# A change to a kernel

A Trainium2 kernel in raw Bass. Each change is traced through the code before it is run; then its result is given, and at the end why.

## The inputs

From the reference program:

~~~python
kernel_name = 'mk_adaln_attn_ffn_d1_seqx_r4_608ff7'
~~~

The reference program's inputs, by name, type and shape:

~~~text
x: float32 [64, 64, 512]
itok_B_0_7: int32 [64]
itok_B_0_6: int32 [64]
L0_cond_weights: float32 [8, 64, 64]
L0_attn_Wq: float32 [512, 2048]
L0_attn_Wk: float32 [512, 2048]
L0_attn_Wv: float32 [512, 2048]
L0_attn_Wb: float32 [512, 16]
L0_attn_bb: float32 [16]
L0_attn_Wg: float32 [512, 2048]
L0_attn_Wo: float32 [2048, 512]
L0_attn_qconv_w: float32 [2048, 4]
L0_attn_qconv_b: float32 [2048]
L0_attn_kconv_w: float32 [2048, 4]
L0_attn_kconv_b: float32 [2048]
L0_attn_qn_w: float32 [128]
L0_attn_qn_b: float32 [128]
L0_attn_kn_w: float32 [128]
L0_attn_kn_b: float32 [128]
L0_cond2_W: float32 [512, 512]
L0_cond2_A: float32 [8, 16, 512]
L0_cond2_Bm: float32 [8, 512, 16]
L0_cond2_scalings: float32 [8]
L0_ffn_weight: float32 [512, 512]
L0_ffn_bias: float32 [512]
~~~

## The kernel

This version passes the check below. Parts that the changes do not touch are left out, as marked.

~~~python
from contextlib import ExitStack
import concourse.bass as bass
from concourse import mybir
F32 = mybir.dt.float32
F32R = mybir.dt.float32r
BF16 = mybir.dt.bfloat16
I32 = mybir.dt.int32
ALU = mybir.AluOpType
ACT = mybir.ActivationFunctionType
AX = mybir.AxisListType
P = 128
LN_EPS = 1e-5
FFN_EPS = 1e-8
QB = 127.0
ROUND = 1.5 * 2.0**23
SPLIT_ORDER = [("o", 0), ("o", 1), ("o", 2), ("o", 3), ("q", 1), ("k", 1), ("g", 1), ("v", 0), ("v", 1),
               ("q", 2), ("k", 2), ("g", 2), ("v", 2), ("v", 3), ("q", 3), ("k", 3), ("g", 3),
               ("q", 0), ("k", 0), ("g", 0)]
FIRST_BLOCKS = [("v", 0), ("v", 1), ("v", 2), ("v", 3), ("q", 0), ("k", 0), ("g", 0)]
RAW_SLOTS = 2
def adaln_attn_ffn(nc, x, subjects, adapters, cond_w, Wq, Wk, Wv, Wb, bb, Wg, Wo, qconv_w, qconv_b,
                   kconv_w, kconv_b, qn_w, qn_b, kn_w, kn_b, W2, A2, B2, scalings, ffn_w, ffn_b, out):
    B, L, D = x.shape
    H = Wb.shape[1]
    DK = Wq.shape[1] // H
    KC = D // P
    TOK = B * L
    GROUP = 1024
    HALF = 512
    GROUPS = TOK // GROUP
    TILES = GROUP // P
    HT = HALF // P
    ROWS = GROUP // L
    HROWS = HALF // L
    SET = 4
    SETS = H // SET
    UNITS = SET * 2
    BLOCKS = len(SPLIT_ORDER)
    NFIRST = len(FIRST_BLOCKS)
    GBLOCKS = SETS * BLOCKS + KC
    NAD, RANK = A2.shape[0], A2.shape[1]
    assert DK == P and D == 512 and NAD * RANK == P and H % SET == 0 and L == 64 and D == SET * P
    x_rows = x.rearrange("b l d -> (b l) d").rearrange("(g i p) d -> g i p d", p=P, i=TILES)
# ... lines 44 to 47 left out
    wo_rows = Wo.rearrange("(s j p) d -> s j p d", s=SETS, j=SET)
    keep_rows = nc.dram_tensor("keep_rows", [H, TOK], F32).ap()
    w2t_rows = nc.dram_tensor("w2t_rows", [D, D], F32).ap()
    lora_parts = nc.dram_tensor("lora_parts", [4, P, D], F32).ap()
    gamma_row = nc.dram_tensor("gamma_row", [D], F32).ap()
    with ExitStack() as ctx:
        def sb(name, shape, dt=F32):
            return ctx.enter_context(nc.sbuf_tensor(name, shape, dt))
        def bank(name):
            return ctx.enter_context(nc.psum_tensor(name, [P, 512], F32))
        def sem(name):
            return ctx.enter_context(nc.semaphore(name))
        ht_hi, ht_lo = sb("ht_hi", [P, KC, GROUP], F32R), sb("ht_lo", [P, KC, GROUP], F32R)
        v = sb("v", [P, TILES, D])
        og_hi, og_lo = sb("og_hi", [P, SET, GROUP], F32R), sb("og_lo", [P, SET, GROUP], F32R)
        acc = sb("acc", [P, TILES, D])
        w_hi = {n: sb(f"w{n}_hi", [P, KC, P], F32R) for n in "qkg"}
        w_lo = {n: sb(f"w{n}_lo", [P, KC, P], F32R) for n in "qkg"}
        w_hi["v"], w_lo["v"] = sb("wv_hi", [P, KC, D], F32R), sb("wv_lo", [P, KC, D], F32R)
        w_hi["o"], w_lo["o"] = sb("wo_hi", [P, SET, D], F32R), sb("wo_lo", [P, SET, D], F32R)
        raw = sb("raw", [P, RAW_SLOTS, D])
        wb_hi, wb_lo = sb("wb_hi", [P, KC, P], F32R), sb("wb_lo", [P, KC, P], F32R)
        tern = sb("tern", [P, KC, D], BF16)
# ... lines 71 to 102 left out
        SETUP_LOADS = 2 * KC + 1 + KC + 4 * SETS + 4 + 1 + 1 + 2
        SETUP_DVE = 33
# ... lines 105 to 111 left out
        h_banks = [pj["q"], pj["k"], cen["q"], cen["k"]]
        names = """passed setup_in wb_in gamma_out lora_out lora_in rows_in w2t_out setup_pool setup_dve setup_act setup_pe setup_ev
            x_in cond_in acc_in keep_out raw_in0 raw_in1
            keep_in0 keep_in1 out_done0 out_done1
            conv_ready w_hi_done w_split aff_q aff_k sqlo_q sqlo_k bias_added out_ready
            ht_mm ht_hi_done ht_lo_done z_mm beta_done keep_done beta_t beta_tok_done
            proj_q proj_k proj_g cen_q cen_k var_q var_k scores pv v_mm o_mm
# ... lines 119 to 123 left out
        S = {n: sem(n) for n in names}
        RAISED = {
# ... lines 126 to 132 left out
        def of_set(name, g, s, n, k):
            return (g * SETS + s) * n + (k + begins_at.get(name, 0))
        def of_group(name, g, n, k):
            return g * n + (k + begins_at.get(name, 0))
        def raise_own(eng, who):
            for name in RAISED[who]:
                eng.sem_inc(S[name], 1)
        def block_no(g, s, c):
            return g * GBLOCKS + s * BLOCKS + NFIRST + c
        def slot_loads(g, s, c):
            assert GBLOCKS % RAW_SLOTS == 0 and BLOCKS % RAW_SLOTS == 0
            return (g * (GBLOCKS // RAW_SLOTS) + s * (BLOCKS // RAW_SLOTS) + (NFIRST + c) // RAW_SLOTS + 1) * 16
        def split_parts(name, j):
            if name in "qkg":
                return w_hi[name][:], w_lo[name][:]
            return w_hi[name][:, j, :], w_lo[name][:, j, :]
        def raw_slot(name, no):
            t = raw[:, no % RAW_SLOTS, :]
            return t.rearrange("p (k c) -> p k c", k=KC) if name in "qkg" else t
        def set_src(name, j, s):
            if name in "qkg":
                return w_heads[name][s, j]
            return wv_parts[s, j] if name == "v" else wo_rows[s, j]
        def passed(eng):
            eng.sem_inc(S["passed"], 1)
        def rows8(ap):
            return ap.rearrange("p (b t) -> p b t", t=L)
# ... lines 160 to 162 left out
        def _(sp):
# ... lines 164 to 199 left out
            for i, t in enumerate((sq_hi["q"], sq_lo["q"], sq_hi["k"], sq_lo["k"])):
                sp.dma_start(lora_parts[i], t[:].bitcast(F32)).then_inc(S["lora_out"], 16)
            sp.wait_ge(S["lora_out"], 64)
            for c, (name, j) in enumerate(FIRST_BLOCKS):
                if c >= RAW_SLOTS:
                    sp.wait_ge(S["w_split"], c - RAW_SLOTS + 1)
                sp.dma_start(raw_slot(name, c), set_src(name, j, 0)).then_inc(S[f"raw_in{c % RAW_SLOTS}"], 16)
            with sp.Fori(0, GROUPS) as g:
                sp.wait_ge(S["pv"], of_set("pv", g, 0, UNITS, 0))
                for i in range(TILES):
                    sp.dma_start(v[:, i, :], x_rows[g, i]).then_inc(S["x_in"], 16)
                sp.wait_ge(S["ht_mm"], of_group("ht_mm", g, TILES, 0))
                for b in range(ROWS):
                    subj = sp.value_load(subj_row[0:1, bass.ds(g * ROWS + b, 1)], min_val=0, max_val=cond_w.shape[0] - 1)
                    at = L * (b % 2)
                    sp.dma_start(cond_pair[at:at + L, b // 2, at:at + L], cond_w[subj]).then_inc(S["cond_in"], 16)
                sp.wait_ge(S["bias_added"], of_group("bias_added", g, TILES, 0))
                for i in range(TILES):
                    sp.dma_start(acc[:, i, :], x_rows[g, i]).then_inc(S["acc_in"], 16)
                for u in range(2):
                    sp.wait_ge(S["keep_done"], of_group("keep_done", g, 4, 2 * u + 2))
                    sp.dma_start(keep_rows[:, bass.ds(g * GROUP + u * HALF, HALF)], r["qk"[u]][0:H, :]
                                 ).then_inc(S["keep_out"], 16)
                with sp.Fori(0, SETS) as s:
                    nxt = (s + 1) % SETS
                    def load_keep(n):
                        sp.wait_ge(S["scanned"], of_set("scanned", g, s, UNITS, max(n - 1, 0)))
                        if n == 0:
                            sp.wait_ge(S["ffn_mm"], of_group("ffn_mm", g, TILES, 0))
                            sp.wait_ge(S["keep_out"], of_group("keep_out", g, 32, 32))
                        row = keep_rows[bass.ds(s * SET + n // 2, 1), bass.ds(g * GROUP + (n % 2) * HALF, HALF)]
                        sp.dma_start(keep[:, n % 2, :], row.broadcast_to([P, HALF])).then_inc(S[f"keep_in{n % 2}"], 16)
                    load_keep(0)
                    load_keep(1)
                    for c, (name, j) in enumerate(SPLIT_ORDER):
                        for n in {9: (2,), 11: (3,), 14: (4,), 16: (5,), 18: (6,), 19: (7,)}.get(c, ()):
                            load_keep(n)
                        ahead = name == "v" or j == 0 and name in "qkg"
                        sp.wait_ge(S["w_split"], block_no(g, s, c - RAW_SLOTS + 1))
                        sp.dma_start(raw_slot(name, NFIRST + c), set_src(name, j, nxt if ahead else s)
                                     ).then_inc(S[f"raw_in{(NFIRST + c) % RAW_SLOTS}"], 16)
                for c in range(KC):
                    sp.wait_ge(S["w_split"], block_no(g, SETS, c - RAW_SLOTS + 1))
                    sp.dma_start(raw_slot("o", NFIRST + c), w2t_rows[c * P:(c + 1) * P, :]
                                 ).then_inc(S[f"raw_in{(NFIRST + c) % RAW_SLOTS}"], 16)
                for i, t in enumerate((sq_hi["q"], sq_lo["q"], sq_hi["k"], sq_lo["k"])):
                    n = "qk"[i // 2]
                    sp.wait_ge(S[f"var_{n}"], of_set(f"var_{n}", g, SETS, UNITS, 0))
                    sp.dma_start(t[:].bitcast(F32), lora_parts[i]).then_inc(S["lora_in"], 16)
                for n, (t, row) in {"q": (gamma_b, gamma_row), "k": (bias_b, ffn_b)}.items():
                    sp.wait_ge(S[f"n_{n}"], of_set(f"n_{n}", g, SETS, UNITS, 0))
                    sp.dma_start(t[:], row.rearrange("(o d) -> o d", o=1).broadcast_to([P, D])).then_inc(S["rows_in"], 16)
                for i in range(TILES):
                    sp.wait_ge(S["bias_added"], of_group("bias_added", g, TILES, i + 1))
                    sp.dma_start(out_rows[g, i], gt[i % 2][:]).then_inc(S[f"out_done{i % 2}"], 16)
            for i in range(2):
                sp.wait_ge(S[f"out_done{i}"], 16 * GROUPS * TILES // 2)
        @block.gpsimd
        def _(pool):
# ... lines 259 to 275 left out
            def split(name, j, no_done, slot_no, landed):
                hi, lo = split_parts(name, j)
                src = raw_slot(name, slot_no)
                pool.wait_ge(S[f"raw_in{slot_no % RAW_SLOTS}"], landed)
                passed(pool)
                nc.gpsimd.tensor_scalar(hi, src, 1.0, 0.0, ALU.mult, ALU.add).then_inc(S["w_hi_done"], 1)
                pool.wait_ge(S["w_hi_done"], no_done)
                nc.gpsimd.tensor_tensor(lo, src, hi.bitcast(F32), ALU.subtract).then_inc(S["w_split"], 1)
            for c, (name, j) in enumerate(FIRST_BLOCKS):
                split(name, j, c + 1, c, (c // RAW_SLOTS + 1) * 16)
            with pool.Fori(0, GROUPS) as g:
                with pool.Fori(0, SETS) as s:
                    pool.wait_ge(S["tap_q"], of_set("tap_q", g, s, UNITS * 3, 0))
                    pool.wait_ge(S["tap_k"], of_set("tap_k", g, s, UNITS * 3, 0))
# ... lines 290 to 293 left out
                    def split_next(first, last):
                        for c in range(first, last):
                            name, j = SPLIT_ORDER[c]
                            if name == "o":
                                pool.wait_ge(S["o_mm"], of_set("o_mm", g, s, TILES, 0))
                                pool.wait_ge(S["h_mm"], of_group("h_mm", g, TILES, 0))
                            elif name == "v":
                                pool.wait_ge(S["v_mm"], of_set("v_mm", g, s, TILES, TILES))
                            else:
                                used = 2 * j if j else UNITS
                                pool.wait_ge(S[f"proj_{name}"], of_set(f"proj_{name}", g, s, UNITS, used))
                            split(name, j, block_no(g, s, c + 1), NFIRST + c, slot_loads(g, s, c))
                    def scale_centred(n):
                        for x_ in "qk":
                            pool.wait_ge(S[f"rs_{x_}"], of_set(f"rs_{x_}", g, s, UNITS, n + 1))
                            nc.gpsimd.tensor_tensor(c_[x_][:], c_[x_][:], r[x_][:], ALU.mult).then_inc(S[f"rc_{x_}"], 1)
                    def affine(n):
                        for x_ in "qk":
                            pool.wait_ge(S[f"n_{x_}"], of_set(f"n_{x_}", g, s, UNITS, n + 1))
                            passed(pool)
                            nc.gpsimd.tensor_scalar(r[x_][:], r[x_][:], ln[x_][:, 2:3], ln[x_][:, 1:2],
                                                    ALU.mult, ALU.add).then_inc(S[f"aff_{x_}"], 1)
                    def silu_hi(x_, n):
                        pool.wait_ge(S[f"silu_{x_}"], of_set(f"silu_{x_}", g, s, UNITS, n + 1))
                        passed(pool)
                        nc.gpsimd.tensor_scalar(s_hi[x_][:], y[x_][:], 1.0, 0.0, ALU.mult, ALU.add
                                                ).then_inc(S[f"shi_{x_}"], 1)
                    def gated_lo(n):
                        pool.wait_ge(S["oghi_done"], of_set("oghi_done", g, s, UNITS, n + 1))
                        cols = slice((n % 2) * HALF, (n % 2 + 1) * HALF)
                        nc.gpsimd.tensor_tensor(og_lo[:, n // 2, cols], gt[n % 3][:], og_hi[:, n // 2, cols].bitcast(F32),
                                                ALU.subtract).then_inc(S["oglo_done"], 1)
                    def square_lo(x_, n):
                        pool.wait_ge(S[f"sqhi_{x_}"], of_set(f"sqhi_{x_}", g, s, UNITS, n + 1))
                        pool.wait_ge(S[f"sq_{x_}"], of_set(f"sq_{x_}", g, s, UNITS, n + 1))
                        nc.gpsimd.tensor_tensor(sq_lo[x_][:], y[x_][:], sq_hi[x_][:].bitcast(F32), ALU.subtract
                                                ).then_inc(S[f"sqlo_{x_}"], 1)
                    early = {0: (0, 2), 1: (2, 6), 2: (7, 9), 3: (9, 11), 4: (12, 14), 5: (14, 16), 7: (17, 19)}
                    late = {1: (6, 7), 3: (11, 12), 5: (16, 17), 7: (19, 20)}
                    for n in range(UNITS):
                        if n > 1:
                            affine(n - 2)
                        if n in early:
                            split_next(*early[n])
                        silu_hi("q", n)
                        silu_hi("k", n)
                        if n > 1:
                            gated_lo(n - 2)
                        if n in late:
                            split_next(*late[n])
                        if n:
                            scale_centred(n - 1)
# ... lines 346 to 349 left out
                    scale_centred(UNITS - 1)
                    affine(UNITS - 1)
                    gated_lo(UNITS - 1)
                for c in range(KC):
                    pool.wait_ge(S["o_mm"], of_set("o_mm", g, SETS, TILES, 0))
                    split("o", c, block_no(g, SETS, c + 1), NFIRST + c, slot_loads(g, SETS, c))
                for i in range(TILES):
                    pool.wait_ge(S["scaled"], of_group("scaled", g, TILES, i + 1))
                    t = gt[i % 2]
                    nc.gpsimd.tensor_tensor(t[:], t[:], bias_b[:], ALU.add).then_inc(S["out_ready"], 1)
                    pool.wait_ge(S["out_ready"], of_group("out_ready", g, TILES, i + 1))
                    nc.gpsimd.tensor_tensor(t[:], t[:], acc[:, i, :], ALU.add).then_inc(S["bias_added"], 1)
        @block.vector
        def _(dve):
            raise_own(dve, "dve")
            count = [0]
            def step(ins):
                count[0] += 1
                ins.then_inc(S["setup_dve"], 1)
                dve.wait_ge(S["setup_dve"], count[0])
            V = nc.vector
# ... lines 371 to 415 left out
            with dve.Fori(0, GROUPS) as g:
# ... lines 417 to 449 left out
                    def silu_lo(x_, n):
                        dve.wait_ge(S[f"shi_{x_}"], of_set(f"shi_{x_}", g, s, UNITS, n + 1))
                        V.tensor_tensor(s_lo[x_][:], y[x_][:], s_hi[x_][:].bitcast(F32), ALU.subtract
                                        ).then_inc(S[f"slo_{x_}"], 1)
# ... lines 454 to 462 left out
                    def weigh(n):
                        dve.wait_ge(S["scores"], of_set("scores", g, s, UNITS, n + 1))
                        dve.wait_ge(S["scanned"], of_set("scanned", g, s, UNITS, n + 1))
                        V.tensor_tensor(decay[:], m0[:], decay[:], ALU.mult).then_inc(S["weighed"], 1)
                    def gate_out(n):
                        t = gt[n % 3]
                        hi = og_hi[:, n // 2, (n % 2) * HALF:(n % 2 + 1) * HALF]
                        dve.wait_ge(S["pv"], of_set("pv", g, s, UNITS, n + 1))
                        dve.wait_ge(S["gated"], of_set("gated", g, s, UNITS, n + 1))
                        V.tensor_tensor(t[:], m1[:], t[:], ALU.mult).then_inc(S["og_done"], 1)
                        dve.wait_ge(S["og_done"], of_set("og_done", g, s, UNITS, n + 1))
                        V.tensor_copy(hi, t[:]).then_inc(S["oghi_done"], 1)
                    def scan(n):
                        dve.wait_ge(S[f"keep_in{n % 2}"], of_set(f"keep_in{n % 2}", g, s, UNITS // 2 * 16, 16 * (n // 2 + 1)))
                        dve.wait_ge(S["pv"], of_set("pv", g, s, UNITS, n))
                        V.tensor_tensor_scan(decay[:], keep[:, n % 2, :], ident4[:].rearrange("p a b -> p (a b)"),
                                             0.0, ALU.mult, ALU.add).then_inc(S["scanned"], 1)
                    def accumulate(i):
                        dve.wait_ge(S["o_mm"], of_set("o_mm", g, s, TILES, i + 1))
                        if i == 0:
                            dve.wait_ge(S["acc_in"], of_group("acc_in", g, 16 * TILES, 16 * TILES))
                        V.tensor_tensor(acc[:, i, :], acc[:, i, :], wo_banks[i % 2][:], ALU.add).then_inc(S["acc_done"], 1)
# ... lines 485 to 514 left out
                def x2_low(u):
                    for i in range(HT * u, HT * u + HT):
                        dve.wait_ge(S["x2_hi"], of_group("x2_hi", g, TILES, i + 1))
                        V.tensor_tensor(og_lo[:, :, i * P:(i + 1) * P], gen[i % 2][:].rearrange("p (k c) -> p k c", k=KC),
                                        og_hi[:, :, i * P:(i + 1) * P].bitcast(F32), ALU.subtract).then_inc(S["x2_lo"], 1)
# ... lines 520 to 529 left out
                SMALL = 10
                def quantize(u):
                    k = [0]
                    def small(ins):
                        k[0] += 1
                        ins.then_inc(S["small"], 1)
                        dve.wait_ge(S["small"], of_group("small", g, 2 * SMALL, SMALL * u + k[0]))
# ... lines 537 to 583 left out
        def _(act):
            raise_own(act, "act")
            A = nc.scalar
# ... lines 587 to 590 left out
            with act.Fori(0, GROUPS) as g:
# ... lines 592 to 599 left out
                with act.Fori(0, SETS) as s:
# ... lines 601 to 612 left out
                    def first_tap(x_, n):
                        i, j = "qk".index(x_), n // 2
                        act.wait_ge(S[f"proj_{x_}"], of_set(f"proj_{x_}", g, s, UNITS, n + 1))
                        act.wait_ge(S[f"sqlo_{x_}"], of_set(f"sqlo_{x_}", g, s, UNITS, n))
                        if n == 0:
                            act.wait_ge(S["keep_done"], of_group("keep_done", g, 4, 4))
                        A.activation(y[x_][:], pj[x_][:], ACT.Identity, scale=conv[:, i, j, 3:4],
                                     bias=conv[:, i, j, 4:5]).then_inc(S[f"tap0_{x_}"], 1)
                    def silu(x_, n):
                        act.wait_ge(S[f"tap_{x_}"], of_set(f"tap_{x_}", g, s, UNITS * 3, 3 * n + 3))
                        A.activation(y[x_][:], y[x_][:], ACT.Silu).then_inc(S[f"silu_{x_}"], 1)
                    def squares(x_, n):
                        act.wait_ge(S[f"cen_{x_}"], of_set(f"cen_{x_}", g, s, UNITS, n + 1))
                        if n:
                            act.wait_ge(S[f"var_{x_}"], of_set(f"var_{x_}", g, s, UNITS, n))
                        A.activation(sq_hi[x_][:], cen[x_][:], ACT.Square).then_inc(S[f"sqhi_{x_}"], 1)
                        A.activation(y[x_][:], cen[x_][:], ACT.Square).then_inc(S[f"sq_{x_}"], 1)
                    def keep_centred(x_, n):
                        act.wait_ge(S[f"n_{x_}"], of_set(f"n_{x_}", g, s, UNITS, n))
                        if n == 0:
                            act.wait_ge(S["bias_added"], of_group("bias_added", g, TILES, 0))
                        A.activation(c_[x_][:], cen[x_][:], ACT.Identity).then_inc(S[f"cc_{x_}"], 1)
                    def gate(n):
                        act.wait_ge(S["proj_g"], of_set("proj_g", g, s, UNITS, n + 1))
                        act.wait_ge(S["oglo_done"], of_set("oglo_done", g, s, UNITS, max(n - 2, 0)))
                        A.activation(gt[n % 3][:], pj["g"][:], ACT.Silu).then_inc(S["gated"], 1)
                    act.wait_ge(S["conv_ready"], of_set("conv_ready", g, s, 1, 1))
                    for n in range(UNITS):
                        first_tap("q", n)
# ... lines 642 to 656 left out
                def x2_high(u):
                    for i in range(HT * u, HT * u + HT):
                        act.wait_ge(S["x2_t"], of_group("x2_t", g, TILES, i + 1))
                        A.activation(og_hi[:, :, i * P:(i + 1) * P], gen[i % 2][:].rearrange("p (k c) -> p k c", k=KC),
                                     ACT.Identity).then_inc(S["x2_hi"], 1)
# ... lines 662 to 672 left out
                def turned(u):
                    for i in range(HT):
                        no = HT * u + i
                        act.wait_ge(S["xq_t"], of_group("xq_t", g, TILES, no + 1))
                        if no >= 2:
                            act.wait_ge(S["ffn_mm"], of_group("ffn_mm", g, TILES, no - 1))
                        A.activation(xqt[i % 2], gen[i % 2][:].bitcast(BF16)[:, 0:D], ACT.Identity).then_inc(S["xqt_ev"], 1)
# ... lines 680 to 686 left out
        def _(pe):
            raise_own(pe, "pe")
            T = nc.tensor
            def three(psum, pairs, start=True, stop=True):
                last = None
                for n, (lh, ll, rh, rl) in enumerate(pairs):
                    for m, (a, b) in enumerate(((lh, rh), (lh, rl), (ll, rh))):
                        last = T.matmul(psum, a, b, start=start and n == 0 and m == 0,
                                        stop=stop and n == len(pairs) - 1 and m == 2)
                return last
# ... lines 697 to 718 left out
                mm.then_inc(S["setup_pe"], 1)
            pe.wait_ge(S["setup_ev"], 8)
            pe.wait_ge(S["setup_dve"], SETUP_DVE)
            with pe.Fori(0, GROUPS) as g:
                pe.wait_ge(S["cond_in"], of_group("cond_in", g, 16 * ROWS, 16 * ROWS))
                pe.wait_ge(S["xqt_ev"], of_group("xqt_ev", g, TILES, 0))
                for i in range(TILES):
# ... lines 726 to 748 left out
                with pe.Fori(0, SETS) as s:
                    def variance(n):
                        for x_ in "qk":
                            pe.wait_ge(S[f"sqhi_{x_}"], of_set(f"sqhi_{x_}", g, s, UNITS, n + 1))
                            pe.wait_ge(S[f"sqlo_{x_}"], of_set(f"sqlo_{x_}", g, s, UNITS, n + 1))
                            pe.wait_ge(S["v_ev"], of_set("v_ev", g, s, TILES, TILES))
                            pe.wait_ge(S[f"t2_{x_}"], of_set(f"t2_{x_}", g, s, UNITS, n))
                            T.matmul(var[x_][:], mean[:], sq_hi[x_][:], start=True, stop=False)
                            T.matmul(var[x_][:], mean[:], sq_lo[x_][:], start=False, stop=True).then_inc(S[f"var_{x_}"], 1)
                    def project(x_, n):
                        j, cols = n // 2, slice((n % 2) * HALF, (n % 2 + 1) * HALF)
                        if n == 0 or n % 2 == 0:
                            c = SPLIT_ORDER.index((x_, j)) + 1 if j else {"q": -2, "k": -1, "g": 0}[x_]
                            pe.wait_ge(S["w_split"], block_no(g, s, c))
                        if x_ == "q":
                            pe.wait_ge(S["gated"], of_set("gated", g, s, UNITS, n))
                        elif x_ == "k":
                            pe.wait_ge(S["tap_k"], of_set("tap_k", g, s, UNITS * 3, 3 * n))
                        else:
                            pe.wait_ge(S["tap_q"], of_set("tap_q", g, s, UNITS * 3, 3 * n + 3))
                        three(pj[x_][:], [(w_hi[x_][:, k, :], w_lo[x_][:, k, :], ht_hi[:, k, cols], ht_lo[:, k, cols])
                                          for k in range(KC)]).then_inc(S[f"proj_{x_}"], 1)
                    def values(i):
                        if i == 0:
                            pe.wait_ge(S["w_split"], block_no(g, s, -3))
                        if i < 2:
                            pe.wait_ge(S[f"t2_{'qk'[i]}"], of_set(f"t2_{'qk'[i]}", g, s, UNITS, 0))
                        else:
                            pe.wait_ge(S["v_ev"], of_set("v_ev", g, s, TILES, i - 1))
                        cols = slice(i * P, (i + 1) * P)
                        three(gen[i % 2][:], [(ht_hi[:, k, cols], ht_lo[:, k, cols], w_hi["v"][:, k, :], w_lo["v"][:, k, :])
                                              for k in range(KC)]).then_inc(S["v_mm"], 1)
                    def centre(x_, n):
                        pe.wait_ge(S[f"slo_{x_}"], of_set(f"slo_{x_}", g, s, UNITS, n + 1))
                        pe.wait_ge(S[f"cc_{x_}"], of_set(f"cc_{x_}", g, s, UNITS, n))
                        if n == 0:
                            pe.wait_ge(S["acc_done"], of_set("acc_done", g, s, TILES, 0))
                            pe.wait_ge(S["beta_done"], of_group("beta_done", g, 2, 2))
                        T.matmul(cen[x_][:], center[:], s_hi[x_][:], start=True, stop=False)
                        T.matmul(cen[x_][:], center[:], s_lo[x_][:], start=False, stop=True).then_inc(S[f"cen_{x_}"], 1)
# ... lines 789 to 798 left out
                    def attend(n):
                        pe.wait_ge(S["weighed"], of_set("weighed", g, s, UNITS, n + 1))
                        pe.wait_ge(S["og_done"], of_set("og_done", g, s, UNITS, n))
                        pe.wait_ge(S["v_ev"], of_set("v_ev", g, s, TILES, HT * (n % 2 + 1)))
                        for i in range(HT):
                            cols = slice(i * P, (i + 1) * P)
                            mm = T.matmul(m1[:, cols], v[:, HT * (n % 2) + i, (n // 2) * P:(n // 2 + 1) * P],
                                          decay[:, cols], start=True, stop=True)
                        mm.then_inc(S["pv"], 1)
                    def project_out(i):
                        if i == 0:
                            pe.wait_ge(S["w_split"], block_no(g, s, 4))
                        if i % HT == 0:
                            pe.wait_ge(S["oglo_done"], of_set("oglo_done", g, s, UNITS, UNITS - 1 + i // HT))
                        if i < 2:
                            pe.wait_ge(S[f"cc_{'qk'[i]}"], of_set(f"cc_{'qk'[i]}", g, s, UNITS, UNITS))
                        else:
                            pe.wait_ge(S["acc_done"], of_set("acc_done", g, s, TILES, i - 1))
                        cols = slice(i * P, (i + 1) * P)
                        three(wo_banks[i % 2][:], [(og_hi[:, j, cols], og_lo[:, j, cols], w_hi["o"][:, j, :], w_lo["o"][:, j, :])
                                              for j in range(SET)]).then_inc(S["o_mm"], 1)
# ... lines 820 to 844 left out
                    attend(UNITS - 1)
                    for i in range(HT, TILES):
                        project_out(i)
                def turn_x2(u):
                    for i in range(HT * u, HT * u + HT):
                        if i < 2:
                            pe.wait_ge(S["acc_done"], of_set("acc_done", g, SETS, TILES, 0))
                        else:
                            pe.wait_ge(S["x2_lo"], of_group("x2_lo", g, TILES, i - 1))
                        for k in range(KC):
                            mm = T.transpose(gen[i % 2][:, k * P:(k + 1) * P], acc[:, i, k * P:(k + 1) * P], ident[:])
                        mm.then_inc(S["x2_t"], 1)
                def adapter_down(u):
                    cols = slice(u * HALF, (u + 1) * HALF)
                    pe.wait_ge(S["x2_lo"], of_group("x2_lo", g, TILES, HT * (u + 1)))
                    if u == 0:
                        pe.wait_ge(S["lora_in"], of_group("lora_in", g, 64, 64))
                    else:
                        pe.wait_ge(S["scaled"], of_group("scaled", g, TILES, HT * u))
                    three(m0[:], [(a_hi[:, k, :], a_lo[:, k, :], og_hi[:, k, cols], og_lo[:, k, cols])
                                  for k in range(KC)]).then_inc(S["xa_mm"], 1)
                def dense(u):
                    if u == 0:
                        pe.wait_ge(S["w_split"], block_no(g, SETS, KC))
                        pe.wait_ge(S["gated"], of_set("gated", g, SETS, UNITS, 0))
                    for i in range(HT):
                        if u:
                            pe.wait_ge(S["quant"], of_group("quant", g, TILES, i + 1))
                            pe.wait_ge(S["ssq"], of_group("ssq", g, TILES, i + 1))
                        cols = slice(u * HALF + i * P, u * HALF + (i + 1) * P)
                        three(h_banks[i][:], [(og_hi[:, k, cols], og_lo[:, k, cols], w_hi["o"][:, k, :], w_lo["o"][:, k, :])
                                              for k in range(KC)], stop=False).then_inc(S["w2_mm"], 1)
                    pe.wait_ge(S["xam_lo"], of_group("xam_lo", g, 2, u + 1))
                    for i in range(HT):
                        cols = slice(i * P, (i + 1) * P)
                        three(h_banks[i][:], [(s_hi["q"][:, cols], s_lo["q"][:, cols], b_hi[:], b_lo[:])],
                              start=False).then_inc(S["h_mm"], 1)
                def ffn(u):
                    def turn(i):
                        no = HT * u + i
                        pe.wait_ge(S["quant"], of_group("quant", g, TILES, no + 1))
                        pe.wait_ge(S["x2_lo"], of_group("x2_lo", g, TILES, TILES))
                        if no >= 2:
                            pe.wait_ge(S["xqt_ev"], of_group("xqt_ev", g, TILES, no - 1))
                        for k in range(KC):
                            mm = T.transpose(gen[i % 2][:].bitcast(BF16)[:, k * P:(k + 1) * P],
                                             xq[i % 2][:, k * P:(k + 1) * P], ident_bf[:])
                        mm.then_inc(S["xq_t"], 1)
                    def product(i):
                        no = HT * u + i
                        pe.wait_ge(S["xqt_ev"], of_group("xqt_ev", g, TILES, no + 1))
                        if no >= 2:
                            pe.wait_ge(S["scaled"], of_group("scaled", g, TILES, no - 1))
                        for k in range(KC):
                            mm = T.matmul((m0, m1)[no % 2][:], xqt[i % 2][:, k * P:(k + 1) * P], tern[:, k, :],
                                          start=(k == 0), stop=(k == KC - 1))
                        mm.then_inc(S["ffn_mm"], 1)
                    turn(0)
                    for i in range(HT):
                        if i + 1 < HT:
                            turn(i + 1)
                        product(i)
# ... lines 907 to 911 left out
                adapter_down(1)
                dense(1)
                ffn(1)
_INS = ['x', 'itok_B_0_7', 'itok_B_0_6', 'L0_cond_weights', 'L0_attn_Wq', 'L0_attn_Wk', 'L0_attn_Wv',
        'L0_attn_Wb', 'L0_attn_bb', 'L0_attn_Wg', 'L0_attn_Wo', 'L0_attn_qconv_w', 'L0_attn_qconv_b',
        'L0_attn_kconv_w', 'L0_attn_kconv_b', 'L0_attn_qn_w', 'L0_attn_qn_b', 'L0_attn_kn_w', 'L0_attn_kn_b',
        'L0_cond2_W', 'L0_cond2_A', 'L0_cond2_Bm', 'L0_cond2_scalings', 'L0_ffn_weight', 'L0_ffn_bias']
_OUTS = [((64, 64, 512), 'float32')]
def kernel(**inputs):
# ... lines 921 to 926 left out
    for name in _INS:
        a = _np.ascontiguousarray(inputs[name])
        arrays[f"in_{name}_dram"] = a
        args.append(nc.dram_tensor(f"in_{name}_dram", a.shape, _mybir.dt.from_np(a.dtype), kind="ExternalInput").ap())
    for i, (shape, dtype) in enumerate(_OUTS):
        dt = _mybir.dt.from_np(_np.dtype(dtype))
        args.append(nc.dram_tensor(f"out_{i}_dram", shape, dt, kind="ExternalOutput").ap())
# ... lines 934 to 937 left out
~~~

## The check

Each version is built for the chip and then run in the instruction-level simulator with its race detector on. The run must end, and the outputs must be finite and agree with the reference within bounds. A version can fail by a data race, a semaphore race, a deadlock, NaN or inf, wrong values, a read of memory that it has not written, or a refusal by the build. The simulator fills memory that was never written with NaN and refuses most reads of bytes that still belong to an earlier tile. The race detector takes semaphore waits and drains, with what follows from them, as order. Queue order serves between TensorE's matmuls and transposes, except in the row-tile case below; on another engine it does not order a compute instruction's write after an earlier compute instruction's read, whatever the distance. It also counts as data races, when nothing orders them, two engines on one PSUM bank and 32-partition quadrant, reads included; two matmuls from different row tiles of one tiling mode into one bank and quadrant; and two Pool instructions in which different Q7 cores both read or both write the same 16 partitions, the cores being counted from each operand's start partition. A wait on an engine's compute instruction covers its earlier compute instructions. Most reads of SBUF or PSUM bytes last written under another tensor's name are refused, padding included.

## Change 1, to the kernel above

~~~diff
--- before.py
+++ after.py
@@ -37,7 +37,7 @@
     UNITS = SET * 2
     BLOCKS = len(SPLIT_ORDER)
     NFIRST = len(FIRST_BLOCKS)
-    GBLOCKS = SETS * BLOCKS + KC
+    GBLOCKS = NFIRST + SETS * BLOCKS
     NAD, RANK = A2.shape[0], A2.shape[1]
     assert DK == P and D == 512 and NAD * RANK == P and H % SET == 0 and L == 64 and D == SET * P
     x_rows = x.rearrange("b l d -> (b l) d").rearrange("(g i p) d -> g i p d", p=P, i=TILES)
@@ -48,6 +48,7 @@
     wo_rows = Wo.rearrange("(s j p) d -> s j p d", s=SETS, j=SET)
     keep_rows = nc.dram_tensor("keep_rows", [H, TOK], F32).ap()
     w2t_rows = nc.dram_tensor("w2t_rows", [D, D], F32).ap()
+    parts = nc.dram_tensor("parts", [SETS + 1, BLOCKS, P, 2, 512], F32).ap()
     lora_parts = nc.dram_tensor("lora_parts", [4, P, D], F32).ap()
     gamma_row = nc.dram_tensor("gamma_row", [D], F32).ap()
     with ExitStack() as ctx:
@@ -61,10 +62,9 @@
         v = sb("v", [P, TILES, D])
         og_hi, og_lo = sb("og_hi", [P, SET, GROUP], F32R), sb("og_lo", [P, SET, GROUP], F32R)
         acc = sb("acc", [P, TILES, D])
-        w_hi = {n: sb(f"w{n}_hi", [P, KC, P], F32R) for n in "qkg"}
-        w_lo = {n: sb(f"w{n}_lo", [P, KC, P], F32R) for n in "qkg"}
-        w_hi["v"], w_lo["v"] = sb("wv_hi", [P, KC, D], F32R), sb("wv_lo", [P, KC, D], F32R)
-        w_hi["o"], w_lo["o"] = sb("wo_hi", [P, SET, D], F32R), sb("wo_lo", [P, SET, D], F32R)
+        w_both = {n: sb(f"w{n}", [P, 2, KC, D if n in "vo" else P], F32R) for n in "qkgvo"}
+        w_hi = {n: w_both[n][:, 0] for n in "qkgvo"}
+        w_lo = {n: w_both[n][:, 1] for n in "qkgvo"}
         raw = sb("raw", [P, RAW_SLOTS, D])
         wb_hi, wb_lo = sb("wb_hi", [P, KC, P], F32R), sb("wb_lo", [P, KC, P], F32R)
         tern = sb("tern", [P, KC, D], BF16)
@@ -112,7 +112,7 @@
         h_banks = [pj["q"], pj["k"], cen["q"], cen["k"]]
         names = """passed setup_in wb_in gamma_out lora_out lora_in rows_in w2t_out setup_pool setup_dve setup_act setup_pe setup_ev
             x_in cond_in acc_in keep_out raw_in0 raw_in1
-            keep_in0 keep_in1 out_done0 out_done1
+            keep_in0 keep_in1 saved_q saved_k saved_g saved_v saved_o wq_in wk_in wg_in wv_in wo_in out_done0 out_done1
             conv_ready w_hi_done w_split aff_q aff_k sqlo_q sqlo_k bias_added out_ready
             ht_mm ht_hi_done ht_lo_done z_mm beta_done keep_done beta_t beta_tok_done
             proj_q proj_k proj_g cen_q cen_k var_q var_k scores pv v_mm o_mm
@@ -137,14 +137,27 @@
         def raise_own(eng, who):
             for name in RAISED[who]:
                 eng.sem_inc(S[name], 1)
-        def block_no(g, s, c):
-            return g * GBLOCKS + s * BLOCKS + NFIRST + c
-        def slot_loads(g, s, c):
-            assert GBLOCKS % RAW_SLOTS == 0 and BLOCKS % RAW_SLOTS == 0
-            return (g * (GBLOCKS // RAW_SLOTS) + s * (BLOCKS // RAW_SLOTS) + (NFIRST + c) // RAW_SLOTS + 1) * 16
+        def block_no(s, c):
+            return s * BLOCKS + NFIRST + c
+        def turned_no(g, c):
+            return g * KC + (GBLOCKS + c)
+        def slot_loads(s, c):
+            assert BLOCKS % RAW_SLOTS == 0
+            return (s * (BLOCKS // RAW_SLOTS) + (NFIRST + c) // RAW_SLOTS + 1) * 16
+        def turned_slot_loads(g, c):
+            assert KC % RAW_SLOTS == 0 and GBLOCKS % RAW_SLOTS == NFIRST % RAW_SLOTS
+            return (g * (KC // RAW_SLOTS) + (GBLOCKS + c) // RAW_SLOTS + 1) * 16
+        def both_parts(name, j):
+            if name in "qkg":
+                return w_both[name][:].rearrange("p t k c -> p t (k c)").bitcast(F32)
+            return w_both[name][:, :, j, :].bitcast(F32)
+        def is_ahead(name, j):
+            return name == "v" or j == 0 and name in "qkg"
+        def loads_in(g, s, k):
+            return ((g - 1) * SETS + s) * 64 + 16 * k
         def split_parts(name, j):
             if name in "qkg":
-                return w_hi[name][:], w_lo[name][:]
+                return w_hi[name], w_lo[name]
             return w_hi[name][:, j, :], w_lo[name][:, j, :]
         def raw_slot(name, no):
             t = raw[:, no % RAW_SLOTS, :]
@@ -200,19 +213,19 @@
             for i, t in enumerate((sq_hi["q"], sq_lo["q"], sq_hi["k"], sq_lo["k"])):
                 sp.dma_start(lora_parts[i], t[:].bitcast(F32)).then_inc(S["lora_out"], 16)
             sp.wait_ge(S["lora_out"], 64)
-            for c, (name, j) in enumerate(FIRST_BLOCKS):
-                if c >= RAW_SLOTS:
-                    sp.wait_ge(S["w_split"], c - RAW_SLOTS + 1)
-                sp.dma_start(raw_slot(name, c), set_src(name, j, 0)).then_inc(S[f"raw_in{c % RAW_SLOTS}"], 16)
-            with sp.Fori(0, GROUPS) as g:
+            def save(name, j, s):
+                sp.dma_start(parts[s, SPLIT_ORDER.index((name, j))], both_parts(name, j)).then_inc(S[f"saved_{name}"], 16)
+            def load_x(g):
                 sp.wait_ge(S["pv"], of_set("pv", g, 0, UNITS, 0))
                 for i in range(TILES):
                     sp.dma_start(v[:, i, :], x_rows[g, i]).then_inc(S["x_in"], 16)
                 sp.wait_ge(S["ht_mm"], of_group("ht_mm", g, TILES, 0))
+                passed(sp)
                 for b in range(ROWS):
                     subj = sp.value_load(subj_row[0:1, bass.ds(g * ROWS + b, 1)], min_val=0, max_val=cond_w.shape[0] - 1)
                     at = L * (b % 2)
                     sp.dma_start(cond_pair[at:at + L, b // 2, at:at + L], cond_w[subj]).then_inc(S["cond_in"], 16)
+            def group(g, first, last):
                 sp.wait_ge(S["bias_added"], of_group("bias_added", g, TILES, 0))
                 for i in range(TILES):
                     sp.dma_start(acc[:, i, :], x_rows[g, i]).then_inc(S["acc_in"], 16)
@@ -229,17 +242,43 @@
                             sp.wait_ge(S["keep_out"], of_group("keep_out", g, 32, 32))
                         row = keep_rows[bass.ds(s * SET + n // 2, 1), bass.ds(g * GROUP + (n % 2) * HALF, HALF)]
                         sp.dma_start(keep[:, n % 2, :], row.broadcast_to([P, HALF])).then_inc(S[f"keep_in{n % 2}"], 16)
+                    def load_parts(name, j):
+                        if name == "o":
+                            sp.wait_ge(S["o_mm"], of_set("o_mm", g, s, TILES, 0))
+                            sp.wait_ge(S["h_mm"], of_group("h_mm", g, TILES, 0))
+                        elif name == "v":
+                            sp.wait_ge(S["v_mm"], of_set("v_mm", g, s, TILES, TILES))
+                        else:
+                            used = 2 * j if j else UNITS
+                            sp.wait_ge(S[f"proj_{name}"], of_set(f"proj_{name}", g, s, UNITS, used))
+                        passed(sp)
+                        sp.dma_start(both_parts(name, j), parts[nxt if is_ahead(name, j) else s, SPLIT_ORDER.index((name, j))]
+                                     ).then_inc(S[f"w{name}_in"], 16)
                     load_keep(0)
                     load_keep(1)
-                    for c, (name, j) in enumerate(SPLIT_ORDER):
-                        for n in {9: (2,), 11: (3,), 14: (4,), 16: (5,), 18: (6,), 19: (7,)}.get(c, ()):
-                            load_keep(n)
-                        ahead = name == "v" or j == 0 and name in "qkg"
-                        sp.wait_ge(S["w_split"], block_no(g, s, c - RAW_SLOTS + 1))
-                        sp.dma_start(raw_slot(name, NFIRST + c), set_src(name, j, nxt if ahead else s)
-                                     ).then_inc(S[f"raw_in{(NFIRST + c) % RAW_SLOTS}"], 16)
+                    if first:
+                        for c, (name, j) in enumerate(SPLIT_ORDER):
+                            for n in {9: (2,), 11: (3,), 14: (4,), 16: (5,), 18: (6,), 19: (7,)}.get(c, ()):
+                                load_keep(n)
+                            sp.wait_ge(S["w_split"], block_no(s, c - RAW_SLOTS + 1))
+                            passed(sp)
+                            done = SPLIT_ORDER[c - RAW_SLOTS]
+                            save(*done, s + 1 if is_ahead(*done) and c >= RAW_SLOTS else s)
+                            sp.dma_start(raw_slot(name, NFIRST + c), set_src(name, j, nxt if is_ahead(name, j) else s)
+                                         ).then_inc(S[f"raw_in{(NFIRST + c) % RAW_SLOTS}"], 16)
+                    else:
+                        for j in range(SET):
+                            load_parts("o", j)
+                        for j, keeps in ((1, (2,)), (2, (3, 4)), (3, (5, 6)), (0, (7,))):
+                            for name in "qkg":
+                                load_parts(name, j)
+                            if j == 1:
+                                for i in range(SET):
+                                    load_parts("v", i)
+                            for n in keeps:
+                                load_keep(n)
                 for c in range(KC):
-                    sp.wait_ge(S["w_split"], block_no(g, SETS, c - RAW_SLOTS + 1))
+                    sp.wait_ge(S["w_split"], turned_no(g, c - RAW_SLOTS + 1))
                     sp.dma_start(raw_slot("o", NFIRST + c), w2t_rows[c * P:(c + 1) * P, :]
                                  ).then_inc(S[f"raw_in{(NFIRST + c) % RAW_SLOTS}"], 16)
                 for i, t in enumerate((sq_hi["q"], sq_lo["q"], sq_hi["k"], sq_lo["k"])):
@@ -249,9 +288,26 @@
                 for n, (t, row) in {"q": (gamma_b, gamma_row), "k": (bias_b, ffn_b)}.items():
                     sp.wait_ge(S[f"n_{n}"], of_set(f"n_{n}", g, SETS, UNITS, 0))
                     sp.dma_start(t[:], row.rearrange("(o d) -> o d", o=1).broadcast_to([P, D])).then_inc(S["rows_in"], 16)
+                if not last:
+                    load_x(g + 1)
+                if first:
+                    for name in "qkg":
+                        sp.wait_ge(S[f"saved_{name}"], 16 * (SETS * 4 + (name == "q")))
+                    sp.wait_ge(S["saved_v"], 16 * (SETS + 1) * SET)
+                    sp.wait_ge(S["saved_o"], 16 * SETS * SET)
                 for i in range(TILES):
                     sp.wait_ge(S["bias_added"], of_group("bias_added", g, TILES, i + 1))
                     sp.dma_start(out_rows[g, i], gt[i % 2][:]).then_inc(S[f"out_done{i % 2}"], 16)
+            load_x(0)
+            for c, (name, j) in enumerate(FIRST_BLOCKS):
+                if c >= RAW_SLOTS:
+                    sp.wait_ge(S["w_split"], c - RAW_SLOTS + 1)
+                    save(*FIRST_BLOCKS[c - RAW_SLOTS], 0)
+                sp.dma_start(raw_slot(name, c), set_src(name, j, 0)).then_inc(S[f"raw_in{c % RAW_SLOTS}"], 16)
+            group(0, True, False)
+            with sp.Fori(1, GROUPS - 1) as g:
+                group(g, False, False)
+            group(GROUPS - 1, False, True)
             for i in range(2):
                 sp.wait_ge(S[f"out_done{i}"], 16 * GROUPS * TILES // 2)
         @block.gpsimd
@@ -283,7 +339,7 @@
                 nc.gpsimd.tensor_tensor(lo, src, hi.bitcast(F32), ALU.subtract).then_inc(S["w_split"], 1)
             for c, (name, j) in enumerate(FIRST_BLOCKS):
                 split(name, j, c + 1, c, (c // RAW_SLOTS + 1) * 16)
-            with pool.Fori(0, GROUPS) as g:
+            def group(g, first):
                 with pool.Fori(0, SETS) as s:
                     pool.wait_ge(S["tap_q"], of_set("tap_q", g, s, UNITS * 3, 0))
                     pool.wait_ge(S["tap_k"], of_set("tap_k", g, s, UNITS * 3, 0))
@@ -296,13 +352,14 @@
                             name, j = SPLIT_ORDER[c]
                             if name == "o":
                                 pool.wait_ge(S["o_mm"], of_set("o_mm", g, s, TILES, 0))
-                                pool.wait_ge(S["h_mm"], of_group("h_mm", g, TILES, 0))
                             elif name == "v":
                                 pool.wait_ge(S["v_mm"], of_set("v_mm", g, s, TILES, TILES))
+                                pool.wait_ge(S["saved_v"], (s + 1) * (16 * SET))
                             else:
                                 used = 2 * j if j else UNITS
                                 pool.wait_ge(S[f"proj_{name}"], of_set(f"proj_{name}", g, s, UNITS, used))
-                            split(name, j, block_no(g, s, c + 1), NFIRST + c, slot_loads(g, s, c))
+                                pool.wait_ge(S[f"saved_{name}"], s * 64 + 16 * (j if j else SET))
+                            split(name, j, block_no(s, c + 1), NFIRST + c, slot_loads(s, c))
                     def scale_centred(n):
                         for x_ in "qk":
                             pool.wait_ge(S[f"rs_{x_}"], of_set(f"rs_{x_}", g, s, UNITS, n + 1))
@@ -333,13 +390,13 @@
                     for n in range(UNITS):
                         if n > 1:
                             affine(n - 2)
-                        if n in early:
+                        if first and n in early:
                             split_next(*early[n])
                         silu_hi("q", n)
                         silu_hi("k", n)
                         if n > 1:
                             gated_lo(n - 2)
-                        if n in late:
+                        if first and n in late:
                             split_next(*late[n])
                         if n:
                             scale_centred(n - 1)
@@ -350,15 +407,20 @@
                     scale_centred(UNITS - 1)
                     affine(UNITS - 1)
                     gated_lo(UNITS - 1)
+                    if first:
+                        pool.wait_ge(S["saved_o"], (s + 1) * (16 * SET))
                 for c in range(KC):
                     pool.wait_ge(S["o_mm"], of_set("o_mm", g, SETS, TILES, 0))
-                    split("o", c, block_no(g, SETS, c + 1), NFIRST + c, slot_loads(g, SETS, c))
+                    split("o", c, turned_no(g, c + 1), NFIRST + c, turned_slot_loads(g, c))
                 for i in range(TILES):
                     pool.wait_ge(S["scaled"], of_group("scaled", g, TILES, i + 1))
                     t = gt[i % 2]
                     nc.gpsimd.tensor_tensor(t[:], t[:], bias_b[:], ALU.add).then_inc(S["out_ready"], 1)
                     pool.wait_ge(S["out_ready"], of_group("out_ready", g, TILES, i + 1))
                     nc.gpsimd.tensor_tensor(t[:], t[:], acc[:, i, :], ALU.add).then_inc(S["bias_added"], 1)
+            group(0, True)
+            with pool.Fori(1, GROUPS) as g:
+                group(g, False)
         @block.vector
         def _(dve):
             raise_own(dve, "dve")
@@ -719,7 +781,7 @@
                 mm.then_inc(S["setup_pe"], 1)
             pe.wait_ge(S["setup_ev"], 8)
             pe.wait_ge(S["setup_dve"], SETUP_DVE)
-            with pe.Fori(0, GROUPS) as g:
+            def group(g, first):
                 pe.wait_ge(S["cond_in"], of_group("cond_in", g, 16 * ROWS, 16 * ROWS))
                 pe.wait_ge(S["xqt_ev"], of_group("xqt_ev", g, TILES, 0))
                 for i in range(TILES):
@@ -755,11 +817,16 @@
                             pe.wait_ge(S[f"t2_{x_}"], of_set(f"t2_{x_}", g, s, UNITS, n))
                             T.matmul(var[x_][:], mean[:], sq_hi[x_][:], start=True, stop=False)
                             T.matmul(var[x_][:], mean[:], sq_lo[x_][:], start=False, stop=True).then_inc(S[f"var_{x_}"], 1)
+                    def weights(name, c, k):
+                        if first:
+                            pe.wait_ge(S["w_split"], block_no(s, c))
+                        elif k:
+                            pe.wait_ge(S[f"w{name}_in"], loads_in(g, s, k))
                     def project(x_, n):
                         j, cols = n // 2, slice((n % 2) * HALF, (n % 2 + 1) * HALF)
                         if n == 0 or n % 2 == 0:
                             c = SPLIT_ORDER.index((x_, j)) + 1 if j else {"q": -2, "k": -1, "g": 0}[x_]
-                            pe.wait_ge(S["w_split"], block_no(g, s, c))
+                            weights(x_, c, j)
                         if x_ == "q":
                             pe.wait_ge(S["gated"], of_set("gated", g, s, UNITS, n))
                         elif x_ == "k":
@@ -770,7 +837,7 @@
                                           for k in range(KC)]).then_inc(S[f"proj_{x_}"], 1)
                     def values(i):
                         if i == 0:
-                            pe.wait_ge(S["w_split"], block_no(g, s, -3))
+                            weights("v", -3, 0)
                         if i < 2:
                             pe.wait_ge(S[f"t2_{'qk'[i]}"], of_set(f"t2_{'qk'[i]}", g, s, UNITS, 0))
                         else:
@@ -807,7 +874,7 @@
                         mm.then_inc(S["pv"], 1)
                     def project_out(i):
                         if i == 0:
-                            pe.wait_ge(S["w_split"], block_no(g, s, 4))
+                            weights("o", 4, SET)
                         if i % HT == 0:
                             pe.wait_ge(S["oglo_done"], of_set("oglo_done", g, s, UNITS, UNITS - 1 + i // HT))
                         if i < 2:
@@ -845,6 +912,10 @@
                     attend(UNITS - 1)
                     for i in range(HT, TILES):
                         project_out(i)
+                    if not first:
+                        for name in "qkgv":
+                            pe.wait_ge(S[f"w{name}_in"], loads_in(g, s, SET))
+                        passed(pe)
                 def turn_x2(u):
                     for i in range(HT * u, HT * u + HT):
                         if i < 2:
@@ -865,7 +936,7 @@
                                   for k in range(KC)]).then_inc(S["xa_mm"], 1)
                 def dense(u):
                     if u == 0:
-                        pe.wait_ge(S["w_split"], block_no(g, SETS, KC))
+                        pe.wait_ge(S["w_split"], turned_no(g, KC))
                         pe.wait_ge(S["gated"], of_set("gated", g, SETS, UNITS, 0))
                     for i in range(HT):
                         if u:
@@ -912,6 +983,9 @@
                 adapter_down(1)
                 dense(1)
                 ffn(1)
+            group(0, True)
+            with pe.Fori(1, GROUPS) as g:
+                group(g, False)
 _INS = ['x', 'itok_B_0_7', 'itok_B_0_6', 'L0_cond_weights', 'L0_attn_Wq', 'L0_attn_Wk', 'L0_attn_Wv',
         'L0_attn_Wb', 'L0_attn_bb', 'L0_attn_Wg', 'L0_attn_Wo', 'L0_attn_qconv_w', 'L0_attn_qconv_b',
         'L0_attn_kconv_w', 'L0_attn_kconv_b', 'L0_attn_qn_w', 'L0_attn_qn_b', 'L0_attn_kn_w', 'L0_attn_kn_b',
~~~

### Trace

1. Hunks in diff order.
- `GBLOCKS` becomes `NFIRST + SETS * BLOCKS`. A DRAM tensor `parts [SETS+1, 20, 128, 2, 512]` is added.
- Hi and lo weights merge into `w_both[n]`. `w_hi` and `w_lo` become views of it.
- Ten semaphores are added: `saved_*` and `w*_in`.
- New count helpers: `block_no(s,c)`, `turned_no`, `slot_loads`, `turned_slot_loads`, `both_parts`, `is_ahead`, `loads_in`.
- Sync: `save`, `load_x` (moved ahead of the first blocks, then to the end of each group), `group`, `load_parts`. Group 0 is peeled, a loop covers 1..2, and group 3 is peeled.
- Pool: group 0 splits all weights, and later groups split only the turned W2. It gains `saved_*` waits and loses the `h_mm` wait.
- PE: `weights` chooses `w_split` or `w{name}_in`, with a closing wait per set and `turned_no` in `dense`.

2. Shapes. TOK = 4096, so GROUPS = 4, TILES = 8, UNITS = 8, HT = 4, BLOCKS = 20, NFIRST = 7. For q, `w_both` is [128,2,4,128]; `p t (k c)` gives [128,2,512]. For v and o, `[:, :, j, :]` is also [128,2,512]. Both match `parts[s, c]`. The partition dim stays dim 0, and both DMA sides are F32, so the Sync queue needs no cast. Per-partition bytes equal the two old tensors, so space does not grow.

3. `w_split` counts. The first blocks give 7. Set s gives block c the count 20s+7+c+1, which is `block_no(s, c+1)`. After the sets the count is 7+20·SETS = GBLOCKS. Turned block c of group g reaches GBLOCKS+4g+c+1 = `turned_no(g, c+1)`. `w_hi_done` uses the same number. PE `dense` waits GBLOCKS+4g+4, which is the fourth turned split. These agree.

4. Raw slots. Block n uses slot n%2 and load n//2+1. For s=1, c=0, n is 27: slot 1, load 14, and `slot_loads` = 10+3+1 = 14. For turned g=1, c=0, n = GBLOCKS+4, and the helper gives 2+GBLOCKS//2+1, the same. GBLOCKS is odd like NFIRST, so `NFIRST + c` names the right slot. Sync at g=1, c=0 waits GBLOCKS+3, so the block that last used that slot has been split.

5. Does each save store the right block? First blocks c=2..6 save v0..v3 and q0 after `w_split` 1..5. In set 0, c=0 takes `SPLIT_ORDER[-2]` = k0 after count 6, and c=1 takes g0 after 7, both to index 0. In set s, c=2 saves o0 to s, c=9 saves v0 to s+1, and c=19 saves q0 to s+1. k0 and g0 follow at the next set's c=0,1 with index s. The last set's k0 and g0 are unsaved, but set 0's copies exist. Later groups read indices 0..SETS-1, all written. Totals: q 4·SETS+1, k and g 4·SETS, v 4·(SETS+1), o 4·SETS. Sync waits exactly these before group 1.

6. Can Pool overwrite a part while it is being saved? Before q1 in set s the wait is 64s+16, and q saves so far are 4s+1. Before q2 it is 64s+32, and before q0 64s+64. For k, k0 at c=0 is save 4s+1, the same count. v waits 64(s+1) with 4+4s saves. o is held by `saved_o` at `(s + 1) * 64` at the set's end, ahead of the next o split and the turned split. A further save of the same name needs the split that follows the wait, so no later increment can stand in for an unfinished one.

Do these waits cycle? q3 is saved at c=16, k3 at c=17 and g3 at c=18. The raw loads of q0, k0 and g0 that Pool needs come at c=17, 18 and 19, at or after those saves on Sync. No new cycle.

7. Groups 1 to 3, weight loads. `load_parts("q",1)` waits `proj_q` +2, the last reader of j=0. PE at n=2 waits `loads_in(g,s,1)`; for g=1, s=0 that is 16. q2 is loaded only after `proj_q` +4, which follows that wait, so one q load is in flight per count. q0 is the fourth, and PE waits 64 at the set's end. v sends four DMAs but is waited only at the full 64. o likewise, at `project_out(0)`. At g=1, s=0 the j=0 and v weights come from Pool splits; PE has already waited `turned_no(0, KC)` on the same Pool queue, which covers them. The o loads wait `o_mm` and the earlier group's `h_mm`, so the turned weights are finished with. The later turned split waits `o_mm`, which follows the `wo_in` wait.

8. Deadlock through the new `load_keep` places? Keep 3 now follows g2, which needs `proj_g` +4, and keep 7 follows g0, which needs `proj_g` +8. If the scan of unit n stood before unit n's taps on the Vector queue, this would close a cycle. `scan(n)` waits `pv` +n, so it needs `attend(n-1)`. That needs scores of unit n-1, so Pool's affine of n-1. Pool issues `affine(n-1)` in iteration n+1, after `silu_hi` of n, which waits on unit n's taps. For n=3 the taps therefore precede the scan, and `project("g",3)` needs only `tap_q`. For n=7, affine(6) lies after the loop's `silu_hi` of 7, so the same holds, and the printed `attend(UNITS - 1)` is at the end of the PE set. The PE driver loop itself is left out.

Keep 2 now follows `v_mm` 8. `scan(2)` waits `attend(1)`, which waits `v_ev` 8, so v is already finished. Keep 4 needs three scans before q3 is loaded; `project("q",6)` already needs gate 5, hence `oglo_done` 3, hence scan 2. No cycle.

9. Pool loses its weight waits in later groups. Does `gated_lo` then overwrite `og_lo` under the previous set's `project_out`? `oghi_done` follows `pv` of unit 0, and PE issues that after all earlier output matmuls. A wait on PE's instruction covers the earlier ones, so the order survives. Does `silu_hi` lose order against `centre`? For n=0 it waits silu, then taps, then `proj`, issued by PE after the former set's centre. For later n, silu already implies `proj` n+1, at least as much as the removed q and k waits gave. Unit 6 had no early split of its own in the old code, which fits this ordering.

10. `load_x(g+1)` now precedes the output stores. `v` is overwritten after all `pv` of group g; each attend waits `v_ev`, so both writers and readers are done. `cond_pair` is overwritten after all `ht_mm`. A use of `v` by `quantize`, `row_stats` or `scale_out` would matter, and those are partly left out. `load_x(0)` also precedes the `w_split` waits. A Pool memset of `cond_pair`, or a setup use of `v`, would need a Sync wait in left-out lines; `lora_out` and the setup work are before it, but the deciding lines are not shown.

11. Build matters. `g - 1` is applied to a loop value starting at 1, so counts stay nonnegative. `parts[s + 1, ...]` reaches SETS, inside the allocated SETS+1. `value_load` is now emitted three times 16, and the printed lines do not show a register shortage. Ten more semaphores stay within the 256 on the core, of which some are reserved, as far as the names show. The last group skips `load_x`, so `x_rows` stays in bounds.

12. Weighing. No count, save or reload disagrees. The riskiest new access is the reload of `w_both` by DMA in group 1 over parts just saved; it is closed by the `saved_*` waits before group 0's output stores and by the `proj`/`v_mm`/`o_mm`/`h_mm` waits in `load_parts`. The residual risk is the earlier `load_x(0)` against unseen setup, which would be a data race. The forecast is a pass.

Verdict before the run: it passes the check (chance of passing: 77 in 100).

### Result

The version failed with a data race.

~~~text
RaceCondition: Single-core race (core 0)
WRITE(gt0) without proper synchronization with prior op READ(gt0) that updates out_done0 to 64, but this WRITE only waited on out_done0 >= 48. The prior op is SDMA packets on HWDGE queue of SP (qSPDynamicHW) engines 0,1,2,3,4,5,6,7,8,9,10,11,12,13,14,15 (#325 on engine 0).
Prior Instruction I-982 :  SP DMACopy wait:S[bias_added]>=8 out=[dt.float32@out_0_dram_set+393216:[[512, 128], [1, 512]]] in=[dt.float32@gt0_set:[[512, 128], [1, 512]]] queue=qSPDynamicHW mode=Copy oob_is_err=True cce_op=AluOpType.bypass single_packet=False ant_dge_precooked=True  update:S[out_done0]+=16
Current Instruction I-3914 : ACT Activation wait:S[oglo_done]>=R[Activation_tmp_3892] out=[dt.float32@gt0_set:[[512, 128], [1, 512]]] in=[dt.float32@pj_q_set:[[512, 128], [1, 512]], 0, 1, 0] func=ActivationFunctionType.Silu  update:S[gated]++1
~~~

## Trying a fix

The message: `gate(0)`'s ACT write of `gt0` is ordered after `out_done0` >= 48 only, while the Sync store that reads `gt0` (tile 6, the fourth on that semaphore) raises it to 64. Nothing in the next group waits for that store. Before, `load_x`'s transfers followed the stores on the Sync queue, so the PE wait on `cond_in` covered their reads. Change 1 put `load_x(g + 1)` ahead of the stores and so lost that order; tile 7 and `gt1` lose it too. PE must wait for both counts, g * 64, before `project("g", 0)`, on which the gate waits. The same slip likely threatens `r`: Pool's `raw_in` waits ordered its work after `keep_out`, and later groups dropped them. Pool should wait for that count.

~~~diff
--- before.py
+++ after.py
@@ -341,4 +341,7 @@
                 split(name, j, c + 1, c, (c // RAW_SLOTS + 1) * 16)
             def group(g, first):
+                if not first:
+                    pool.wait_ge(S["keep_out"], of_group("keep_out", g, 32, 32))
+                    passed(pool)
                 with pool.Fori(0, SETS) as s:
                     pool.wait_ge(S["tap_q"], of_set("tap_q", g, s, UNITS * 3, 0))
@@ -783,4 +786,7 @@
             pe.wait_ge(S["setup_dve"], SETUP_DVE)
             def group(g, first):
+                if not first:
+                    for i in range(2):
+                        pe.wait_ge(S[f"out_done{i}"], of_group(f"out_done{i}", g, 16 * TILES // 2, 0))
                 pe.wait_ge(S["cond_in"], of_group("cond_in", g, 16 * ROWS, 16 * ROWS))
                 pe.wait_ge(S["xqt_ev"], of_group("xqt_ev", g, TILES, 0))
~~~

PE reaches `project("g", 0)` of group g only after all 4g stores from each of `gt0` and `gt1`, and `proj_g` carries that to the gate. The stores need no later PE work, so no cycle appears there. Pool's wait needs `keep_done`, likely raised before the sets without Pool; that left-out part is one risk. Another order that the dropped Pool waits gave may still show as a race. Chance of passing: 72 in 100.

The patched version passed the check.

The run confirms that the two `out_done` waits on PE and the `keep_out` wait on Pool together pass; the patched version was not run on a chip. The missing order before `gate` is supplied, but at the head of PE's group, wider than needed: group-start work again waits for the stores. Order before `project("g", 0)` or in `gate` would be narrower. The threat to `r` is a guess that rests on left-out lines, and no run tested that hunk alone. "Nothing in the next group waits for that store" says more than the message shows: only that nothing on the way to that gate does, since left-out lines may wait for it later in the group.

## Why change 1 failed

Within one queue of one DMA engine, a later packet's write comes after an earlier packet's read, so a finished later load over the same engines vouches for the stores' reads. The x and conditioning loads did that while they stood behind the stores; issued before them, they cover nothing.

A chip has the same unordered pair: by the Trainium skill's DMA page a store's reads are known to be finished by its completion semaphore, or by a later completion behind it in the same queue of one engine, and `gate(0)` waits for neither. A late store could send gate values to `out`. No run shows how often.

The trace in hindsight. Step 10 went wrong. It named the move, "`load_x(g+1)` now precedes the output stores", but asked mainly about the destinations, `v` and `cond_pair`. It never asked what the loads' old place after the stores had ordered. The next group's first DMAs after the move are `acc_in`, `keep_out`, `keep_in` and the weight reloads. In the printed code none of their completions is waited for on the way to `gate(0)`: `acc_in` is waited in `accumulate`, `keep_in` in `scan`, and `weights` waits for no reload at k = 0.

Step 12 then ranked the `w_both` reload as the riskiest access and never considered `gt`. Its residual worry, `load_x(0)` against the setup, is not what was reported, and the patched version keeps that call in place.

Recounted, the weight, slot and save counts of steps 3 to 6 hold.

To carry over. When a DMA load is moved ahead of stores on the same queue, check not only its own destination but whether its completion had been the only thing telling a later writer that those stores had finished reading their source.
